# A change to a kernel

A Trainium2 kernel in raw Bass. Each change is traced through the code before it is run; then its result is given, and at the end why.

## The inputs

The reference program's inputs, by name, type and shape:

~~~text
x: float32 [32, 128, 128]
ctx_512: float32 [32, 128, 64]
g_xattn: float32 [1]
g_ffn: float32 [1]
L0_xattn_Wq: float32 [128, 1024]
L0_xattn_Wk: float32 [64, 1024]
L0_xattn_Wv: float32 [64, 1024]
L0_xattn_Wo: float32 [1024, 128]
L0_xattn_bo: float32 [128]
L0_ffn_gate_w: float32 [32, 128]
L0_ffn_gate_bias: float32 [32]
L0_ffn_expert_gate: float32 [32, 64, 128]
L0_ffn_expert_up: float32 [32, 64, 128]
L0_ffn_expert_down: float32 [32, 128, 64]
L0_ffn_shared_gate: float32 [128, 128]
L0_ffn_shared_up: float32 [128, 128]
L0_ffn_shared_down: float32 [128, 128]
~~~

## The kernel

This version passes the check below. Parts that the changes do not touch are left out, as marked.

~~~python
from contextlib import ExitStack
import concourse.bass as bass
from concourse import mybir
F32 = mybir.dt.float32
F32R = mybir.dt.float32r
BF16 = mybir.dt.bfloat16
I32 = mybir.dt.int32
ACT = mybir.ActivationFunctionType
ALU = mybir.AluOpType
AX_X = mybir.AxisListType.X
P = 128
NB = 32
D = 128
HEADS, HD, CD = 16, 64, 64
PAIRS = HEADS // 2
CB = 4
NCH = NB // CB
CT = CB * P
NE, EI = 32, 64
GROUPS, GE = 4, 8
GROUPS_TAKEN = 2
UNITS = NE // 2 + 1
FW = UNITS * P
WCOLS = 3 * FW
WSTEP = WCOLS // NB
SCALE = float(HD) ** -0.5
ROUTED_SCALING = 2.5
EPS = 1e-5
LOWEST, PICKED = -1.0e30, 3.0e38
GUESS_SCALE = 1.36 * 2.0 ** -66
NEWTON_STEPS = 3
RSTD_LEVELS = 3 + 3 * NEWTON_STEPS
RSTD_STEPS = RSTD_LEVELS + 1
ROUTE_STEPS = 48
WARM_UP, GAP_1, GAP_2, GAP_3 = 5, 1, 3, 1
LAG = 4
SLOTS = 6
ROUTE_FROM, ROUTE_PLACES = 2 * 3 + 1, 21
HIDS = 5
UPS = 3
WBC_SLOTS = 4
WBC_GROUPS = (UNITS - 1) // 2
WEIGHTS_AT = 14
X2_AT = 15
LN_AT = {0: range(0, 8), 1: range(8, RSTD_LEVELS)}
AHEAD = 2
STATS_AT = {2: (2,), 3: (3,), 4: (4,), 5: (5,), 6: (6, 7)}
NB_SEAM = (NCH - 2) * CB
SEAM = {4: (1, 4), 5: (4, 9), 6: (9, 15), 7: (15, 21)}
LATE = {NB - 2: 3, NB - 1: 8}
NORM_AT = {(4, 1): ((NB - 1, 0),), (5, 1): ((NB - 1, 1),)}
def build(nc, x, ctx_nat, ctx_t, g_xattn, g_ffn, wq_t, wk_t, wv_t, wo, bo, router_t, router_bias, experts, out):
    with ExitStack() as stack:
        def sb(name, shape, dt=F32):
            return stack.enter_context(nc.sbuf_tensor(name, shape, dt))
        def sem(name):
            return stack.enter_context(nc.semaphore(name))
        def raw(ap):
            return ap.bitcast(F32)
        def flat(ap, n):
            return ap.rearrange({3: "p a b -> p (a b)", 4: "p a b c -> p (a b c)"}[n])
# ... lines 62 to 65 left out
        gates = sb("gates", [P, 2])
        tanh_g = sb("tanh_g", [P, 2])
        bo_bc = sb("bo_bc", [P, D])
        bo_gated = sb("bo_gated", [P, D])
        area = sb("area", [P, 6, 1024])
        wq_pair, wk_diag, wv_diag, wo_pair = (
            area[:, i, :].rearrange("p (h n) -> p h n", h=PAIRS) for i in range(4))
        probs_t = area[:, 0:2, :].rearrange("p a n -> p (a n)").rearrange("p (k h n) -> p k h n", k=4, h=4)
# ... lines 74 to 77 left out
        result, y_t = tokens[:, 2 + HIDS, :], tokens[:, 3 + HIDS, :]
        a_hi = sb("a_hi", [P, PAIRS, P], F32R)
        a_lo = sb("a_lo", [P, PAIRS, P], F32R)
        c_pair = sb("c_pair", [P, PAIRS, D])
        ctx_keys = sb("ctx_keys", [P, CB, 3 * CD])
        u_odd = sb("u_odd", [P, 2, 2, CT])
# ... lines 84 to 109 left out
        x2t = sb("x2t", [P, CT])
        x2t_hi = sb("x2t_hi", [P, 2, CT], F32R)
        x2t_lo = sb("x2t_lo", [P, 2, CT], F32R)
        spare = sb("spare", [P, 2 * CB * NE])
        silu_low, risen = spare[:, 0:CB * NE], spare[:, CB * NE:2 * CB * NE]
        ln_large = spare[:, 0:8 * NB_SEAM].rearrange("p (k n) -> p k n", k=8)
        top_in_group = silu_low.rearrange("p (b g k) -> p b g k", b=CB, g=GROUPS)
        group_score = sb("group_score", [P, CB, GROUPS + 6])
        group_pick = sb("group_pick", [P, CB, 8])
        group_mask = sb("group_mask", [P, CB, GROUPS])
        masked = sb("masked", [P, CB, NE])
        expert_top = sb("expert_top", [P, CB, 8])
        expert_left = sb("expert_left", [P, CB, NE])
        weight = sb("weight", [P, CB, NE])
        weight_inv = sb("weight_inv", [P, CB])
        weight_rows = sb("weight_rows", [NE, CT])
        wbc = sb("wbc", [P, WBC_SLOTS, 2, CT])
        rows_dram = nc.dram_tensor("rows_dram", (NCH, NE, CT), F32, kind="Internal").ap()
        inverse_dram = nc.dram_tensor("inverse_dram", (2, 2, 2 * CT), F32, kind="Internal").ap()
        bank = [stack.enter_context(nc.psum_tensor(f"bank{i}", [P, 512], F32)) for i in range(8)]
        scores_ps, st_ps, u_ps, ut_ps, small_ps = bank[0:2], bank[2:4], bank[4:6], bank[6], bank[7]
        early_ps = ((bank[6:8], bank[4:6]), (bank[0:2], bank[4:6]))
        gate_ps, up_ps, route_ps, y_ps, misc_ps = bank[0:2], bank[2:5], bank[5], bank[6], bank[7]
        x_in = [sem("x_in0"), sem("x_in1")]
        wqk_in, wvo_in, small_in, router_in = sem("wqk_in"), sem("wvo_in"), sem("small_in"), sem("router_in")
        keys_in = [sem(f"keys_in{b}") for b in range(CB)]
        raw_in = [sem(f"raw_in{b}") for b in range(CB)]
        wraw_in = [sem("wraw_in0"), sem("wraw_in1")]
        maxrow_in = [sem("maxrow_in0"), sem("maxrow_in1")]
        result_free = sem("result_free")
        zeroed, const_step, const_ready = sem("zeroed"), sem("const_step"), sem("const_ready")
        neg_zeroed, neg_ready = sem("neg_zeroed"), sem("neg_ready")
        tanh_ready, bo_ready = sem("tanh_ready"), sem("bo_ready")
        fold_done, ahi_ready, alo_ready, c_ready = (
            sem("fold_done"), sem("ahi_ready"), sem("alo_ready"), sem("c_ready"))
        ln_step, xn_ready = [sem("ln_step"), sem("ln2_step")], sem("xn_ready")
        rstd_step, means_kept = [sem("rstd_step"), sem("rstd2_step")], sem("means_kept")
        xt_done, xhi_ready, xlo_ready = sem("xt_done"), sem("xhi_ready"), sem("xlo_ready")
        g_done, ghi_ready, glo_ready = sem("g_done"), sem("ghi_ready"), sem("glo_ready")
        ctxhi_ready, ctx_ready = sem("ctxhi_ready"), sem("ctx_ready")
        warm_ready = sem("warm_ready")
        waits_passed, loads_begun = sem("waits_passed"), sem("loads_begun")
        wsplit_hi, wsplit_ready = sem("wsplit_hi"), sem("wsplit_ready")
        smax_done, max_ready = sem("smax_done"), sem("max_ready")
        maxt_done, maxt_ready = sem("maxt_done"), sem("maxt_ready")
        st_done, exp_ready = sem("st_done"), sem("exp_ready")
# ... lines 156 to 170 left out
        def wait(eng, s, value):
            if isinstance(value, int) and value <= 0:
                return
            eng.wait_ge(s, value)
        x_dram = x.rearrange("b n d -> n b d")
        out_dram = out.rearrange("b n d -> n b d")
        def pairs_of(h):
            return slice(4 * h, 4 * h + 4)
        def rows(q):
            return slice(q * HD, q * HD + HD)
        def in_chunks(eng, body):
            body(0, True, False)
            with eng.Fori(1, NCH - 1) as c:
                body(c, False, False)
            body(NCH - 1, False, True)
        def in_all_chunks(body):
            for c in range(NCH):
                body(c, c % 2, c == 0, c == NCH - 1)
        def halved(half):
            return slice(half * CT // 2, (half + 1) * CT // 2)
        def routed_at(c, u, offset):
            return c + 1 < NCH and u == offset
# ... lines 193 to 197 left out
        def steps_before(c):
            return ROUTE_STEPS * c + (1 if c > 0 else 0)
        block = stack.enter_context(nc.Block())
        @block.sync
        def _(sp):
            def wait_first(s, value):
                wait(sp, s, value)
                sp.sem_inc(loads_begun, 1)
            def load_keys(b, t):
                sp.dma_start(ctx_keys[:, b, :].rearrange("m (k d) -> m k d", d=CD)[:, 0:3:2, :],
                             ctx_nat[:, bass.ds(t, 1), :].broadcast_to([P, 2, CD])).then_inc(keys_in[b], 16)
            def load_raw(b, tokens):
                sp.dma_start(ctx_raw[:, b, :], ctx_t[:, bass.ds(tokens, P)]).then_inc(raw_in[b], 16)
            def load_weights(slot, cols):
                sp.dma_start(w_raw[:, slot, :], experts[:, bass.ds(cols, WSTEP)]).then_inc(wraw_in[slot], 16)
# ... lines 213 to 223 left out
            def store_inverse(t, parity):
                wait_first(inverse_ready, t + 1)
                sp.dma_start(inverse_dram[parity].rearrange("q (p n) -> (q p) n", n=HEADS), inverse[:, parity, :])\
                    .then_inc(inverse_out, 16)
# ... lines 228 to 234 left out
            def load_diag(diag, w, q, arrived):
                sp.dma_start(diag[rows(q), :, q * CD:q * CD + CD],
                             w.rearrange("(p q r) n -> q r p n", q=2, r=HD)[q]).then_inc(arrived, 16)
            sp.dma_start(x_sb[:, 0:CB, :], x_dram[:, 0:CB, :]).then_inc(x_in[0], 16)
            sp.dma_start(wq_pair, wq_t.rearrange("(p r) n -> r p n", r=P)).then_inc(wqk_in, 16)
            sp.wait_ge(zeroed, 2)
            for q in range(2):
                load_diag(wk_diag, wk_t, q, wqk_in)
            load_raw(0, 0)
            for q in range(2):
                load_diag(wv_diag, wv_t, q, wvo_in)
            sp.dma_start(wo_pair, wo.rearrange("(p r) n -> r p n", r=P)).then_inc(wvo_in, 16)
            for n, g in enumerate((g_xattn, g_ffn)):
                sp.dma_start(gates[:, n:n + 1], g.rearrange("(a n) -> a n", a=1).broadcast_to([P, 1]))\
# ... lines 249 to 263 left out
            def attention(c, first, last):
                for b in range(CB):
                    t = CB * c + b
                    if not (last and b == CB - 1):
                        load_max_row(t + 1, (b + 1) % 2, t - 1)
                    if not (first and b == 0):
                        spread_sums(t - 1, (b - 1) % 2)
                    if not last:
                        wait_first(ctx_ready, t + 1)
                        load_raw(b, (t + CB) * P)
                    if not (last and b >= 2):
                        wait_first(wsplit_ready, t + 1)
                        load_weights(b % 2, (t + 2) * WSTEP)
                    if not (last and b > 0):
                        wait_first(u_done, 4 * t)
                        load_keys((b - 1) % CB, t - 1 + CB)
                    if not (first and b == 0):
                        store_inverse(t - 1, (b - 1) % 2)
                        spread_inverse(t - 1, (b - 1) % 2)
            in_chunks(sp, attention)
            def store_rows(c):
                wait_first(wt_ready, c + 1)
                sp.dma_start(rows_dram[bass.ds(c, 1), :, :].rearrange("a e n -> (a e) n"), weight_rows[:])\
                    .then_inc(rows_out, 16)
# ... lines 288 to 298 left out
            def store_result(c):
                wait_first(result_ready, c + 1)
                sp.dma_start(out_dram[:, bass.ds(c * CB, CB), :], result.rearrange("p (b d) -> p b d", b=CB))\
                    .then_inc(result_free, 16)
# ... lines 303 to 331 left out
        def _(pool):
            nc.gpsimd.memset(wk_diag, 0.0).then_inc(zeroed, 1)
            nc.gpsimd.memset(wv_diag, 0.0).then_inc(zeroed, 1)
            nc.gpsimd.memset(ones_col[:], 1.0).then_inc(const_step, 1)
            nc.gpsimd.memset(ident[:], 0.0).then_inc(const_step, 1)
# ... lines 337 to 362 left out
            def add_bias(t, c):
                pool.wait_ge(xn_ready, CB * (c + 1))
                tile = x_sb[:, bass.ds(t, 1), :].rearrange("p a d -> p (a d)")
                nc.gpsimd.tensor_tensor(tile, tile, bo_gated[:], ALU.add).then_inc(bias_added, 1)
# ... lines 367 to 370 left out
            def x2t_low(c, parity):
                pool.wait_ge(x2hi_ready, c + 1)
                nc.gpsimd.tensor_tensor(x2t_lo[:, parity, :], x2t[:], raw(x2t_hi[:, parity, :]), ALU.subtract)\
                    .then_inc(x2lo_ready, 1)
            def attention(c, first, last):
                for b in range(CB):
                    t = CB * c + b
                    split_weights(b % 2, t, 2 * c + b // 2, NB if last else t + CB)
                    add_bias(t, c)
                    if last and b == 2:
                        x2t_low(0, 0)
                    if not last:
                        split_context(b, t + CB, c + 1)
# ... lines 384 to 397 left out
        def _(act):
            def xt_high(i):
                act.wait_ge(xt_done, i + 1)
                wait(act, g_done, 8 * i)
                nc.scalar.activation(xnt_hi[:], ut_ps[:], ACT.Copy).then_inc(xhi_ready, 1)
            def g_high(g, ring, banks=range(4)):
                for j in banks:
                    act.wait_ge(g_done, 4 * g + j + 1)
                    wait(act, st_done, 8 * g - 8)
                    nc.scalar.activation(g_hi[:, ring, 2 * j:2 * j + 2, :],
                                         bank[j][:].rearrange("p (h n) -> p h n", h=2), ACT.Copy)\
                        .then_inc(ghi_ready, 1)
            def max_out(t, parity, loads_before):
                act.wait_ge(maxt_done, t + 1)
                wait(act, maxrow_in[parity], 32 * loads_before)
                nc.scalar.activation(max_t[:, parity, :], small_ps[0:HEADS, 0:P], ACT.Copy).then_inc(maxt_ready, 1)
            def u_out(t, parity, h, q):
                act.wait_ge(u_done, 4 * t + 2 * h + q + 1)
                wait(act, norm_ready[q], t - 1)
                held = slice(0, CD + 1 if q == 0 else P)
                nc.scalar.activation(u_raw[parity][held, q, h, :], u_ps[q][held, :], ACT.Copy).then_inc(u_ready, 1)
            def x2t_out(c, ps=misc_ps):
                act.wait_ge(xt_done, NCH + c + 1)
                wait(act, x2lo_ready, c)
                nc.scalar.activation(x2t[:], ps[:], ACT.Copy).then_inc(x2t_ready, 1)
            def x2t_high(c, parity):
                act.wait_ge(x2t_ready, c + 1)
                wait(act, up_done, UNITS * (c - 1))
                nc.scalar.activation(x2t_hi[:, parity, :], x2t[:], ACT.Copy).then_inc(x2hi_ready, 1)
            def sigmoid_high(c, ps=route_ps):
                act.wait_ge(logits_done, c + 1)
                nc.scalar.activation(ps[:, 3 * CB * NE:4 * CB * NE], ps[:, 0:CB * NE], ACT.Tanh, scale=0.5).then_inc(sig_ready, 1)
            def sigmoid_low(c, ps=route_ps):
                act.wait_ge(route_step, steps_before(c) + 1)
                nc.scalar.activation(silu_low, ps[:, CB * NE:2 * CB * NE], ACT.Silu if c > 0 else ACT.Exp)\
                    .then_inc(sig_ready, 1)
            for i in range(2):
                act.wait_ge(fold_done, i + 1)
                half = slice(4 * i, 4 * i + 4)
                nc.scalar.activation(a_hi[:, half, :], scores_ps[i][:].rearrange("p (h n) -> p h n", h=4), ACT.Copy,
                                     scale=SCALE).then_inc(ahi_ready, 1)
            xt_high(0)
            act.wait_ge(small_in, 16 * 3)
            nc.scalar.activation(tanh_g[:], gates[:], ACT.Tanh).then_inc(tanh_ready, 1)
            act.wait_ge(tanh_ready, 1)
            nc.scalar.activation(bo_gated[:], bo_bc[:], ACT.Copy, scale=tanh_g[:, 0:1]).then_inc(bo_ready, 1)
            g_high(0, 0)
            for i in range(2):
                act.wait_ge(fold_done, i + 3)
                nc.scalar.activation(c_pair[:, 4 * i:4 * i + 4, :], u_ps[i][:].rearrange("p (h n) -> p h n", h=4),
                                     ACT.Copy, scale=tanh_g[:, 0:1]).then_inc(c_ready, 1)
            g_high(1, 1, range(3))
            max_out(0, 0, 0)
            g_high(1, 1, range(3, 4))
            def exp_of(t, h, q):
                k = 2 * h + q
                act.wait_ge(st_done, 4 * t + k + 1)
                wait(act, u_done, 4 * t + k - 3)
                nc.scalar.activation(probs_t[:, k, :, :], st_ps[q][:].rearrange("p (h n) -> p h n", h=4), ACT.Exp)\
                    .then_inc(exp_ready, 1)
            def attention(c, first, last):
                for b in range(CB):
                    t = CB * c + b
                    exp_of(t, 0, 0)
                    exp_of(t, 0, 1)
                    if not (last and b == CB - 1):
                        max_out(t + 1, (b + 1) % 2, 2 * c + (b - 1) // 2 + 1)
                    if not (first and b == 0):
                        for q in range(2):
                            u_out(t - 1, (b - 1) % 2, 1, q)
                    if last and b == CB - 1:
                        x2t_out(1, scores_ps[1])
                    if not last and b == 1:
                        xt_high(c + 1)
                    if last and b == 1:
                        x2t_high(0, 0)
                    exp_of(t, 1, 0)
                    exp_of(t, 1, 1)
                    if last and b == 1:
                        sigmoid_high(0, ut_ps)
                    u_out(t, b % 2, 0, 0)
                    if b % 2 == 1 and not last:
                        g_high(2 * c + 2 + b // 2, b // 2)
                    u_out(t, b % 2, 0, 1)
                    if last and b == 0:
                        x2t_out(0, ut_ps)
                    if last and b == 1:
                        sigmoid_low(0, ut_ps)
            def weights_out(c, ps=misc_ps):
                act.wait_ge(wt_done, c + 1)
                wait(act, rows_out, 16 * c)
                nc.scalar.activation(weight_rows[:], ps[0:NE, :], ACT.Copy).then_inc(wt_ready, 1)
            in_chunks(act, attention)
            for q in range(2):
                u_out(NB - 1, (NB - 1) % 2, 1, q)
            weights_out(0, y_ps)
            def hidden_high(c, u):
                act.wait_ge(hid_ready, UNITS * c + u + 1)
                wait(act, down_done, free_of(SLOTS, c, u))
                nc.scalar.activation(hid_hi[:, u % SLOTS, :], hid[:, u % HIDS, :], ACT.Copy).then_inc(hidhi_ready, 1)
            def y_out(c, cols=slice(0, CT)):
                act.wait_ge(down_done, UNITS * (c + 1))
                nc.scalar.activation(y_t[:, cols], y_ps[:, cols], ACT.Copy).then_inc(yt_ready, 1)
            def experts_of(c, parity, first, last):
                for u in range(UNITS):
                    act.wait_ge(gate_done, UNITS * c + u + 1)
                    if u == 2:
                        act.wait_ge(hid_ready, UNITS * c + 1)
                    else:
                        wait(act, gated_ready, (UNITS - 1) * c + (u - 2 if u > 0 else 0))
                    nc.scalar.activation(silu_g[:, u % 2, :], gate_ps[u % 2][:], ACT.Silu).then_inc(silu_ready, 1)
                    if u >= 2:
# ... lines 510 to 530 left out
        def _(dve):
            def wait_first(s, value):
                dve.wait_ge(s, value)
                dve.sem_inc(waits_passed, 1)
            def tile_of(t):
                return x_sb[:, bass.ds(t, 1), :].rearrange("p a d -> p (a d)")
# ... lines 537 to 543 left out
            def batch_stats(t, b):
                wait_first(x2_ready, t + 1)
                nc.vector.bn_stats(bn6[:, 1, b, :], tile_of(t)).then_inc(ln_step[1], 1)
            def batch_mean(t, b):
                wait_first(ln_step[1], 2 * t + 1)
                nc.vector.bn_aggr(mean_var_now[:, b, :], bn6[:, 1, b, :]).then_inc(ln_step[1], 1)
            def keep_means(t):
                wait_first(ln_step[1], 2 * t + 2 * CB)
                nc.vector.tensor_copy(mean_var[:, 1, bass.ds(t, CB), :], mean_var_now[:]).then_inc(means_kept, 1)
            def rstd_level(which, n, batches, level):
                width = batches.stop - batches.start
                scratch = ln_small if width <= 2 * CB else ln_large
                v, w, bits, first_guess, odd_guess, even_guess, square, product = (
                    scratch[:, k, 0:width] for k in range(8))
                variance, base, stepped = mean_var[:, which, batches, 1], RSTD_STEPS * n, rstd_step[which]
                i, newton_op = divmod(level - 3, 3)
                if level == 0:
                    if which:
                        dve.wait_ge(means_kept, batches.stop // CB)
                    else:
                        dve.wait_ge(ln_step[0], 2 * batches.stop)
                    nc.vector.tensor_scalar(v, variance, EPS, None, ALU.add).then_inc(stepped, 1)
                    nc.vector.tensor_scalar(w, variance, EPS, -0.5, ALU.add, ALU.mult).then_inc(stepped, 1)
                elif level == 1:
                    dve.wait_ge(stepped, base + 2)
                    nc.vector.tensor_scalar(bits.bitcast(I32), v.bitcast(I32), 1, 0x7fffffff,
                                            ALU.logical_shift_right, ALU.bitwise_xor).then_inc(stepped, 1)
                elif level == 2:
                    dve.wait_ge(stepped, base + 3)
                    nc.vector.tensor_scalar(first_guess, bits, GUESS_SCALE, None, ALU.mult).then_inc(stepped, 1)
                else:
                    guesses = (first_guess, odd_guess, even_guess, rstd[:, which, batches])
                    dve.wait_ge(stepped, base + level + 1)
                    if newton_op == 0:
                        ins = nc.vector.tensor_tensor(square, guesses[i], guesses[i], ALU.mult)
                    elif newton_op == 1:
                        ins = nc.vector.tensor_tensor(product, square, w, ALU.mult)
                    else:
                        ins = nc.vector.scalar_tensor_tensor(guesses[i + 1], product, 1.5, guesses[i], ALU.add, ALU.mult)
                    ins.then_inc(stepped, 1)
            def apply(which, t):
                for b in range(CB):
# ... lines 586 to 588 left out
            def ln_apply(n, t):
                dve.wait_ge(rstd_step[0], RSTD_STEPS * (n + 1 if isinstance(n, int) and n < AHEAD else AHEAD + 1))
                wait(dve, xt_done, n)
                apply(0, t)
            def ln2_apply(n, t):
                dve.wait_ge(rstd_step[1], RSTD_STEPS * (1 if t < NB_SEAM else 2))
                wait(dve, xt_done, NCH + n)
                apply(1, t)
            def xt_low(i):
                dve.wait_ge(xhi_ready, i + 1)
                nc.vector.tensor_tensor(xnt_lo[:], ut_ps[:], raw(xnt_hi[:]), ALU.subtract).then_inc(xlo_ready, 1)
            def g_low(g, ring, banks=range(4)):
                for j in banks:
                    dve.wait_ge(ghi_ready, 4 * g + j + 1)
                    nc.vector.tensor_tensor(g_lo[:, ring, 2 * j:2 * j + 2, :],
                                            bank[j][:].rearrange("p (h n) -> p h n", h=2),
                                            raw(g_hi[:, ring, 2 * j:2 * j + 2, :]), ALU.subtract)\
                        .then_inc(glo_ready, 1)
            def take_max(t, parity, h, q, ps=scores_ps):
                dve.wait_ge(smax_done, 4 * t + 2 * h + q + 1)
                wait(dve, maxt_done, t - 1)
                first = q * PAIRS + 4 * h
                nc.vector.tensor_reduce(row_max[:, parity, first:first + 4],
                                        ps[q][:].rearrange("p (h m) -> p h m", h=4), AX_X, ALU.max)\
                    .then_inc(max_ready, 1)
            def invert(t, parity):
                dve.wait_ge(sums_in, 32 * t + 32)
                wait(dve, inverse_out, 16 * (t - 1))
                nc.vector.reciprocal(inverse[:, parity, :], sums[:, parity, :]).then_inc(inverse_ready, 1)
            def normalise(t, parity, q):
                dve.wait_ge(inverse_in, 32 * t + 32)
                wait(dve, attn_done, t - 1)
                nc.vector.tensor_tensor(u_t[rows(q), parity, :, :].rearrange("p i n -> p (i n)"),
                                        u_raw[parity][rows(q), q, :, :].rearrange("p h n -> p (h n)"),
                                        inverse_bc[rows(q), :, :].rearrange("p h n -> p (h n)"), ALU.mult)\
                    .then_inc(norm_ready[q], 1)
            def residual(t, projected=small_ps[:, D:2 * D]):
                dve.wait_ge(bias_added, t + 1)
                dve.wait_ge(attn_done, t + 1)
                tile = x_sb[:, bass.ds(t, 1), :].rearrange("p a d -> p (a d)")
                nc.vector.tensor_tensor(tile, projected, tile, ALU.add).then_inc(x2_ready, 1)
            def step(ins):
                ins.then_inc(route_step, 1)
                counted[0] += 1
            def so_far(c, alone=False):
                (wait_first if alone else dve.wait_ge)(route_step, steps_before(c) + counted[0])
            counted = [0]
            routed = [route_ps]
            def quarter(i):
                return routed[0][:, i * CB * NE:(i + 1) * CB * NE]
            def group_top():
                return quarter(1)[:, 0:CB * 8].rearrange("p (b k) -> p b k", k=8)
            def group_left():
                return quarter(1)[:, CB * 8:CB * (8 + GROUPS + 6)].rearrange("p (b k) -> p b k", k=GROUPS + 6)
            def weight_sum(i):
                return quarter(1)[:, CB * 24 + i * CB:CB * 24 + (i + 1) * CB]
            def by_tile(ap):
                return ap.rearrange("p (b e) -> p b e", e=NE)
            def logits_below(c, ps=route_ps):
                counted[0], routed[0] = 0, ps
                dve.wait_ge(sig_ready, 2 * c + 1)
                step(nc.vector.tensor_scalar(quarter(1), quarter(0), -1.0, None, ALU.min))
# ... lines 651 to 657 left out
            def sigmoid_low(c):
                so_far(c)
                step(nc.vector.tensor_tensor(quarter(1), silu_low, quarter(1), ALU.mult))
            def sigmoid_rise(c):
                so_far(c)
                step(nc.vector.tensor_tensor(risen, risen, quarter(1), ALU.subtract))
            def sigmoid_risen(c):
                so_far(c)
                step(nc.vector.scalar_tensor_tensor(risen, quarter(0), -1.0, risen, ALU.is_gt, ALU.mult))
            def scores_of(c):
                so_far(c)
                step(nc.vector.tensor_tensor(quarter(2), quarter(1), risen, ALU.add))
            def choices(c):
                so_far(c)
                step(nc.vector.tensor_tensor(by_tile(quarter(3)), by_tile(quarter(2)),
                                             bias_bc[:].unsqueeze(1).broadcast_to([P, CB, NE]), ALU.add))
            def best_in_groups(c):
                so_far(c, alone=True)
                for i in range(CB):
                    for g in range(GROUPS):
# ... lines 678 to 682 left out
            def best_groups(c):
                so_far(c, alone=True)
                for i in range(CB):
                    step(nc.vector.max(group_top()[:, i, :], group_score[:, i, :]))
            def take_groups(c):
                so_far(c)
                step(nc.vector.tensor_copy(group_pick[:, :, 0:GROUPS_TAKEN], group_top()[:, :, 0:GROUPS_TAKEN]))
            def mark_groups(c):
                so_far(c, alone=True)
                for i in range(CB):
                    step(nc.vector.match_replace(group_left()[:, i, :], group_pick[:, i, :], group_score[:, i, :], PICKED))
            def mask_groups(c):
                so_far(c)
                step(nc.vector.tensor_scalar(group_mask[:], group_left()[:, :, 0:GROUPS], PICKED, None, ALU.is_equal))
# ... lines 697 to 702 left out
            def best_experts(c):
                so_far(c, alone=True)
                for i in range(CB):
                    step(nc.vector.max(expert_top[:, i, :], masked[:, i, :]))
            def mark_experts(c):
                so_far(c, alone=True)
                for i in range(CB):
                    step(nc.vector.match_replace(expert_left[:, i, :], expert_top[:, i, :], masked[:, i, :], PICKED))
# ... lines 711 to 714 left out
            def picked_sum(c):
                so_far(c)
                step(nc.vector.tensor_reduce(weight_sum(0), by_tile(quarter(0)), AX_X, ALU.add))
            def picked_guard(c):
                so_far(c)
                step(nc.vector.tensor_scalar(weight_sum(1), weight_sum(0), 1e-20, None, ALU.add))
            def picked_inverse(c):
                so_far(c)
                step(nc.vector.reciprocal(weight_inv[:], weight_sum(1)))
# ... lines 724 to 726 left out
                wait(dve, wt_done, c)
                nc.vector.scalar_tensor_tensor(weight[:], by_tile(quarter(0)), ROUTED_SCALING,
                                               weight_inv[:].unsqueeze(2).broadcast_to([P, CB, NE]),
                                               ALU.mult, ALU.mult).then_inc(weight_ready, 1)
            route_levels = (
                logits_below, sigmoid_high, sigmoid_low, sigmoid_rise, sigmoid_risen, scores_of, choices,
                best_in_groups, group_scores, best_groups, take_groups, mark_groups, mask_groups, mask_experts,
                best_experts, mark_experts, picked_scores, picked_sum, picked_guard, picked_inverse, weights_of)
            def route_chunk_0(a, b):
                for level in route_levels[a:b]:
                    level(0)
            nc.vector.memset(c_pair[:, 0:4, :], 0.0).then_inc(warm_ready, 1)
            nc.vector.memset(raw(neg_ones[:]), 0.0).then_inc(neg_zeroed, 1)
            dve.wait_ge(neg_zeroed, 1)
            for q in range(2):
                nc.vector.memset(raw(neg_ones[q * HD:q * HD + 1, :]), -1.0).then_inc(neg_ready, 1)
            dve.wait_ge(x_in[0], 16)
            chunk_stats(0)
            for level in range(RSTD_LEVELS):
                rstd_level(0, 0, slice(0, CB), level)
            ln_apply(0, 0)
            for i in range(2):
                dve.wait_ge(ahi_ready, i + 1)
                half = slice(4 * i, 4 * i + 4)
                nc.vector.scalar_tensor_tensor(a_lo[:, half, :], scores_ps[i][:].rearrange("p (h n) -> p h n", h=4), SCALE,
                                               raw(a_hi[:, half, :]), ALU.mult, ALU.subtract).then_inc(alo_ready, 1)
            xt_low(0)
            g_low(0, 0)
            for h in range(2):
                for q in range(2):
                    take_max(0, 0, h, q, early_ps[0][h])
            g_low(1, 1)
            for h in range(2):
                for q in range(2):
                    take_max(1, 1, h, q, early_ps[1][h])
            dve.wait_ge(router_in, 32)
            dve.wait_ge(x_in[1], 16)
            dve.wait_ge(const_ready, 6)
            chunk_stats(1)
            def attention(c, first, last):
                for b in range(CB):
                    t = CB * c + b
                    for h in range(2):
                        step_of_chunk = 2 * b + h
                        if not (last and b >= 2):
                            for q in range(2):
                                take_max(t + 2, b % 2, h, q)
                        if h == 0 and not first:
                            batch_stats(t - CB, b)
                        if h == 1:
                            if not (first and b == 0):
                                invert(t - 1, (b - 1) % 2)
                            if not (first and b < 2):
                                normalise(t - 2, b % 2, 1)
                        if step_of_chunk == 2 and first:
                            ln_apply(1, CB)
                        if first:
                            for n in STATS_AT.get(step_of_chunk, ()):
                                chunk_stats(n)
                        if h == 1 and b % 2 == 1 and not last:
                            g_low(2 * c + 2 + b // 2, b // 2)
                        if h == 1:
                            if not (first and b < 3):
                                residual(t - 3)
                            if not first:
                                batch_mean(t - CB, b)
                                if b == CB - 1:
                                    keep_means(t - b - CB)
                        if first:
                            for level in LN_AT.get(step_of_chunk, ()):
                                rstd_level(0, 1, slice(CB, 2 * CB), level)
                        elif not last and step_of_chunk == 1:
                            ln_apply(c + 1, t - b + CB)
                        if last:
                            if step_of_chunk == 0:
                                for level in range(RSTD_LEVELS):
                                    rstd_level(1, 0, slice(0, NB_SEAM), level)
                                ln2_apply(0, 0)
                            if step_of_chunk == 4:
                                ln2_apply(1, CB)
                            if step_of_chunk in SEAM:
                                route_chunk_0(*SEAM[step_of_chunk])
                        if h == 0 and not (first and b < 2):
                            normalise(t - 2, b % 2, 0)
                        if step_of_chunk == 2 and not last:
                            xt_low(c + 1)
                        if step_of_chunk == 3 and last:
                            route_levels[0](0, ut_ps)
                        if first and step_of_chunk == 7:
                            for level in range(RSTD_LEVELS):
                                rstd_level(0, 2, slice(2 * CB, NB), level)
            in_chunks(dve, attention)
            residual(NB - 3)
            normalise(NB - 2, (NB - 2) % 2, 0)
            invert(NB - 1, (NB - 1) % 2)
            normalise(NB - 2, (NB - 2) % 2, 1)
            def levels_at(c, parity, u, place, first, last):
                if first:
                    for t, q in NORM_AT.get((u, place), ()):
                        normalise(t, t % 2, q)
                if first and place == 1:
                    for t, at in LATE.items():
                        if u == at:
                            residual(t, misc_ps[:, 0:D])
# ... lines 831 to 843 left out
                if not last and 0 <= at < places:
                    for level in route_levels[1 + at * levels // places:1 + (at + 1) * levels // places]:
                        level(c + 1)
            def result_of(c, half=None):
                cols, batches = slice(0, CT), slice(CB * c, CB * c + CB)
                if half is not None:
                    cols, batches = halved(half), slice(CB * c + half * CB // 2, CB * c + (half + 1) * CB // 2)
                dve.wait_ge(y_done, c + 1 + (half or 0))
                dve.wait_ge(result_free, 16 * c + 16)
                nc.vector.scalar_tensor_tensor(
                    result[:, cols], (route_ps if half else misc_ps)[:, cols], tanh_g[:, 1:2],
                    x_sb[:, batches, :].rearrange("p b d -> p (b d)"), ALU.mult, ALU.add)\
                    .then_inc(result_ready, 1)
# ... lines 857 to 893 left out
            for i in range(2):
                result_of(NCH - 1, i)
        @block.tensor
        def _(pe):
            def split_product(ps, w, x, start=True, stop=True):
                (wh, wl), (xh, xl) = w, x
                nc.tensor.matmul(ps, wh, xh, start=start, stop=False)
                nc.tensor.matmul(ps, wl, xh, start=False, stop=False)
                return nc.tensor.matmul(ps, wh, xl, start=False, stop=stop)
            def transpose_norm(n, ps):
                pe.wait_ge(xn_ready, CB * n + CB)
                for i in range(CB):
                    ins = nc.tensor.transpose(ps[:, i * P:(i + 1) * P], xn[:, i, :], ident[:])
                ins.then_inc(xt_done, 1)
            def g_project(ring, chunk, bank_free):
                pe.wait_ge(xlo_ready, chunk + 1)
                for j in range(4):
                    s, value = bank_free[j // 2]
                    wait(pe, s, value + j % 2)
                    if j % 2 == 0:
                        pe.wait_ge(alo_ready, j // 2 + 1)
                    for i in range(2):
                        p = 2 * j + i
                        cols = slice(ring * 2 * P, (ring + 1) * 2 * P)
                        ins = split_product(bank[j][:, i * 2 * P:(i + 1) * 2 * P],
                                            (a_hi[:, p, :], a_lo[:, p, :]), (xnt_hi[:, cols], xnt_lo[:, cols]))
                    ins.then_inc(g_done, 1)
            def max_scores(t, b, nth, h, ps=scores_ps):
                pe.wait_ge(ghi_ready, 4 * nth + 2 * h + 2)
                if ps is scores_ps:
                    if b % 2 == 0 and h == 0:
                        pe.wait_ge(glo_ready, 4 * nth + 2)
                    wait(pe, max_ready, 4 * t + 2 * h)
                pe.wait_ge(ctx_ready, t + 1)
                cols = slice((b % 2) * P, (b % 2 + 1) * P)
                for i in range(4):
                    for q in range(2):
                        ins = nc.tensor.matmul(ps[q][:, i * P:(i + 1) * P],
                                               g_hi[rows(q), (b // 2) % 2, 4 * h + i, cols], ctx_hi[rows(q), b % CB, :],
                                               start=True, stop=True)
                        if i == 3:
                            ins.then_inc(smax_done, 1)
            def transpose_max(t, parity):
                pe.wait_ge(max_ready, 4 * t + 4)
                wait(pe, x2_ready, t - 4)
                wait(pe, maxt_ready, t)
                nc.tensor.transpose(small_ps[0:HEADS, 0:P], row_max[:, parity, :], ident[:]).then_inc(maxt_done, 1)
            def scores(t, b, nth, h, loads, projections):
                if h == 0:
# ... lines 943 to 946 left out
                for q in range(2):
                    nc.tensor.matmul(st_ps[q][:], ctx_hi[rows(q), b, :], g_hi[rows(q), b // 2, pairs_of(h), cols],
                                     start=True, stop=False)
                for q in range(2):
                    nc.tensor.matmul(st_ps[q][:], ctx_lo[rows(q), b, :], g_hi[rows(q), b // 2, pairs_of(h), cols],
                                     start=False, stop=False)
                for q in range(2):
                    nc.tensor.matmul(st_ps[q][:], ctx_hi[rows(q), b, :], g_lo[rows(q), b // 2, pairs_of(h), cols],
                                     start=False, stop=False)
                for q in range(2):
                    nc.tensor.matmul(st_ps[q][:], neg_ones[rows(q), :], max_rows[rows(q), b % 2, pairs_of(h), :],
                                     start=False, stop=True).then_inc(st_done, 1)
            def weigh(t, b, h, q, loads):
                k = 2 * h + q
                pe.wait_ge(exp_ready, 4 * t + k + 1)
                wait(pe, u_ready, 4 * t + k - 1)
                if k == 0:
                    pe.wait_ge(keys_in[b], 16 * loads)
                keys = ctx_keys[:, b, 0:CD + 1] if q == 0 else ctx_keys[:, b, CD:3 * CD]
                nc.tensor.matmul(u_ps[q][0:CD + 1 if q == 0 else P, :], keys,
                                 probs_t[:, k, :, :].rearrange("p i n -> p (i n)"), start=True, stop=True).then_inc(u_done, 1)
            def route(c, ps):
                pe.wait_ge(x2t_ready, c + 1)
                for i in range(CB):
                    ins = nc.tensor.matmul(ps[:, i * NE:(i + 1) * NE], x2t[:, i * P:(i + 1) * P], router_w[:],
                                           start=True, stop=True)
                ins.then_inc(logits_done, 1)
            def transpose_weights(c, ps):
                pe.wait_ge(weight_ready, c + 1)
                for i in range(CB):
                    ins = nc.tensor.transpose(ps[0:NE, i * P:(i + 1) * P], weight[:, i, :], ident[:])
                ins.then_inc(wt_done, 1)
            def project_out(t, parity, maxima, ps=small_ps[:, D:2 * D]):
                for q in range(2):
                    pe.wait_ge(norm_ready[q], t + 1)
                pe.wait_ge(maxt_ready, maxima)
                for p in range(PAIRS):
                    ins = nc.tensor.matmul(ps, u_t[:, parity, p, :], c_pair[:, p, :], start=p == 0, stop=p == PAIRS - 1)
                ins.then_inc(attn_done, 1)
            def fold(left, right, banks):
                for i in range(2):
                    for j in range(4):
                        p = 4 * i + j
                        ins = nc.tensor.matmul(banks[i][:, j * P:(j + 1) * P], left[:, p, :], right[:, p, :],
                                               start=True, stop=True)
                    ins.then_inc(fold_done, 1)
            def keep_busy(products, ps=small_ps):
                for _ in range(products):
                    nc.tensor.matmul(ps[:], c_pair[:, 0, :], c_pair[:, 0:4, :], start=True, stop=True)
            pe.wait_ge(warm_ready, 1)
            keep_busy(WARM_UP)
            pe.wait_ge(wqk_in, 16 * 3)
            fold(wq_pair, wk_diag, scores_ps)
            pe.wait_ge(const_ready, 6)
            transpose_norm(0, ut_ps)
            keep_busy(GAP_1)
            g_project(0, 0, ((glo_ready, -2), (glo_ready, -2)))
            pe.wait_ge(wvo_in, 16 * 3)
            fold(wv_diag, wo_pair, u_ps)
            max_scores(0, 0, 0, 0, early_ps[0][0])
            pe.wait_ge(c_ready, 2)
            max_scores(0, 0, 0, 1, early_ps[0][1])
            g_project(1, 0, ((glo_ready, 1), (glo_ready, 3)))
            transpose_max(0, 0)
            pe.wait_ge(maxt_ready, 1)
            pe.wait_ge(glo_ready, 4 + 2)
            max_scores(1, 1, 0, 0, early_ps[1][0])
            max_scores(1, 1, 0, 1, early_ps[1][1])
            keep_busy(GAP_2)
            def attention(c, first, last):
                for b in range(CB):
                    t = CB * c + b
                    started = not (first and b == 0)
                    if started and not (last and b >= 2):
                        max_scores(t + 2, b + 2, 2 * c + (b + 2) // 2, 0)
                    scores(t, b, 2 * c + b // 2, 0, 2 * c + b // 2 + 1,
                           {0: 2 * c + 2, 2: None if last else 2 * c + 3}.get(b))
                    if not started:
                        max_scores(t + 2, b + 2, 2 * c + (b + 2) // 2, 0)
                    if not (last and b == CB - 1):
                        transpose_max(t + 1, (b + 1) % 2)
                    if not started:
                        keep_busy(GAP_3, ut_ps)
                    if started:
                        for q in range(2):
                            weigh(t - 1, (b - 1) % CB, 1, q, c + (b > 0))
                    if b == 1 and not last:
                        transpose_norm(c + 1, ut_ps)
                    if last and b == 1:
                        route(0, ut_ps)
                    if last and b == CB - 1:
                        pe.wait_ge(max_ready, 4 * NB)
                        transpose_norm(c + 2, scores_ps[1])
                    if last and b == CB - 1:
                        pe.wait_ge(x2_ready, t - 3)
                    if not (first and b < 3):
                        project_out(t - 3, (b + 1) % 2, t + 1 if last and b == CB - 1 else t + 2)
                    if not (last and b >= 2):
                        max_scores(t + 2, b + 2, 2 * c + (b + 2) // 2, 1)
                    scores(t, b, 2 * c + b // 2, 1, 2 * c + b // 2 + 1, None)
                    weigh(t, b, 0, 0, c + 1)
                    if last and b == 0:
                        transpose_norm(c + 1, ut_ps)
                    if b % 2 == 1 and not last:
                        g_project(b // 2, c + 1, ((max_ready, 4 * (t + 2) + 3), (exp_ready, 4 * t + 3)))
                    weigh(t, b, 0, 1, c + 1)
            pe.wait_ge(neg_ready, 2)
# ... lines 1054 to 1060 left out
            def weight_halves(kind, u):
                cols = slice(kind * FW + u * P, kind * FW + (u + 1) * P)
                return w_hi[:, cols], w_lo[:, cols]
            x2_halves = [(x2t_hi[:, i, :], x2t_lo[:, i, :]) for i in range(2)]
            def down(c, u):
# ... lines 1066 to 1072 left out
                split_product(y_ps[:], weight_halves(2, u), (hid_hi[:, u % SLOTS, :], hid_lo[:, u % SLOTS, :]),
                              start=u == 0, stop=u == UNITS - 1).then_inc(down_done, 1)
            def transpose_y(c, half=None):
                pe.wait_ge(yt_ready, c + 1 + (half or 0))
                ps = route_ps if half else misc_ps
                for i in range(CB) if half is None else range(half * CB // 2, (half + 1) * CB // 2):
                    ins = nc.tensor.transpose(ps[:, i * P:(i + 1) * P], y_t[:, i * P:(i + 1) * P], ident[:])
                ins.then_inc(y_done, 1)
            def experts_of(c, parity, first, last):
                for u in range(UNITS):
# ... lines 1083 to 1128 left out
def kernel(x, ctx_512, g_xattn, g_ffn, L0_xattn_Wq, L0_xattn_Wk, L0_xattn_Wv, L0_xattn_Wo, L0_xattn_bo,
# ... lines 1130 to 1136 left out
    def up(w, shared):
        return np.concatenate([np.asarray(shared).T, np.asarray(w).reshape(NE * EI, D).T], axis=1)
# ... lines 1139 to 1143 left out
    arrays = {
        "x": lay(x), "ctx_nat": lay(ctx.transpose(1, 0, 2)), "ctx_t": lay(np.tile(ctx.reshape(NB * P, CD).T, (2, 1))),
# ... lines 1146 to 1151 left out
    ins = [nc.dram_tensor(n, a.shape, F32, kind="ExternalInput").ap() for n, a in arrays.items()]
    out = nc.dram_tensor("out", (NB, P, D), F32, kind="ExternalOutput").ap()
    build(nc, *ins, out)
    r = run_bass_kernel_spmd(nc, [arrays], core_ids=[0])
    return r.results[0]["out"]
~~~

## The check

Each version is built for the chip and then run in the instruction-level simulator with its race detector on. The run must end, and the outputs must be finite and agree with the reference within bounds. A version can fail by a data race, a semaphore race, a deadlock, NaN or inf, wrong values, a read of memory that it has not written, or a refusal by the build. The simulator fills memory that was never written with NaN and refuses most reads of bytes that still belong to an earlier tile. The race detector takes semaphore waits and drains, with what follows from them, as order. Queue order serves between TensorE's matmuls and transposes, except in the row-tile case below; on another engine it does not order a compute instruction's write after an earlier compute instruction's read, whatever the distance. It also counts as data races, when nothing orders them, two engines on one PSUM bank and 32-partition quadrant, reads included; two matmuls from different row tiles of one tiling mode into one bank and quadrant; and two Pool instructions in which different Q7 cores both read or both write the same 16 partitions, the cores being counted from each operand's start partition. A wait on an engine's compute instruction covers its earlier compute instructions. Most reads of SBUF or PSUM bytes last written under another tensor's name are refused, padding included.

## Change 1, to the kernel above

~~~diff
--- before.py
+++ after.py
@@ -32,7 +32,7 @@
 RSTD_LEVELS = 3 + 3 * NEWTON_STEPS
 RSTD_STEPS = RSTD_LEVELS + 1
 ROUTE_STEPS = 48
-WARM_UP, GAP_1, GAP_2, GAP_3 = 5, 1, 3, 1
+WARM_UP, GAP = 5, 1
 LAG = 4
 SLOTS = 6
 ROUTE_FROM, ROUTE_PLACES = 2 * 3 + 1, 21
@@ -431,24 +431,27 @@
                 act.wait_ge(route_step, steps_before(c) + 1)
                 nc.scalar.activation(silu_low, ps[:, CB * NE:2 * CB * NE], ACT.Silu if c > 0 else ACT.Exp)\
                     .then_inc(sig_ready, 1)
-            for i in range(2):
+            def a_high(i):
                 act.wait_ge(fold_done, i + 1)
                 half = slice(4 * i, 4 * i + 4)
                 nc.scalar.activation(a_hi[:, half, :], scores_ps[i][:].rearrange("p (h n) -> p h n", h=4), ACT.Copy,
                                      scale=SCALE).then_inc(ahi_ready, 1)
+            a_high(0)
             xt_high(0)
+            a_high(1)
             act.wait_ge(small_in, 16 * 3)
             nc.scalar.activation(tanh_g[:], gates[:], ACT.Tanh).then_inc(tanh_ready, 1)
             act.wait_ge(tanh_ready, 1)
             nc.scalar.activation(bo_gated[:], bo_bc[:], ACT.Copy, scale=tanh_g[:, 0:1]).then_inc(bo_ready, 1)
             g_high(0, 0)
-            for i in range(2):
-                act.wait_ge(fold_done, i + 3)
-                nc.scalar.activation(c_pair[:, 4 * i:4 * i + 4, :], u_ps[i][:].rearrange("p (h n) -> p h n", h=4),
-                                     ACT.Copy, scale=tanh_g[:, 0:1]).then_inc(c_ready, 1)
             g_high(1, 1, range(3))
             max_out(0, 0, 0)
             g_high(1, 1, range(3, 4))
+            for i in range(2):
+                act.wait_ge(fold_done, i + 3)
+                nc.scalar.activation(c_pair[:, 4 * i:4 * i + 4, :],
+                                     early_ps[0][0][i][:].rearrange("p (h n) -> p h n", h=4),
+                                     ACT.Copy, scale=tanh_g[:, 0:1]).then_inc(c_ready, 1)
             def exp_of(t, h, q):
                 k = 2 * h + q
                 act.wait_ge(st_done, 4 * t + k + 1)
@@ -745,12 +748,14 @@
             for level in range(RSTD_LEVELS):
                 rstd_level(0, 0, slice(0, CB), level)
             ln_apply(0, 0)
-            for i in range(2):
+            def a_low(i):
                 dve.wait_ge(ahi_ready, i + 1)
                 half = slice(4 * i, 4 * i + 4)
                 nc.vector.scalar_tensor_tensor(a_lo[:, half, :], scores_ps[i][:].rearrange("p (h n) -> p h n", h=4), SCALE,
                                                raw(a_hi[:, half, :]), ALU.mult, ALU.subtract).then_inc(alo_ready, 1)
+            a_low(0)
             xt_low(0)
+            a_low(1)
             g_low(0, 0)
             for h in range(2):
                 for q in range(2):
@@ -774,6 +779,8 @@
                         if h == 0 and not first:
                             batch_stats(t - CB, b)
                         if h == 1:
+                            if first and b >= 2:
+                                normalise(t - 2, b % 2, 0)
                             if not (first and b == 0):
                                 invert(t - 1, (b - 1) % 2)
                             if not (first and b < 2):
@@ -806,7 +813,7 @@
                                 ln2_apply(1, CB)
                             if step_of_chunk in SEAM:
                                 route_chunk_0(*SEAM[step_of_chunk])
-                        if h == 0 and not (first and b < 2):
+                        if h == 0 and not first:
                             normalise(t - 2, b % 2, 0)
                         if step_of_chunk == 2 and not last:
                             xt_low(c + 1)
@@ -983,28 +990,23 @@
                 for p in range(PAIRS):
                     ins = nc.tensor.matmul(ps, u_t[:, parity, p, :], c_pair[:, p, :], start=p == 0, stop=p == PAIRS - 1)
                 ins.then_inc(attn_done, 1)
-            def fold(left, right, banks):
-                for i in range(2):
-                    for j in range(4):
-                        p = 4 * i + j
-                        ins = nc.tensor.matmul(banks[i][:, j * P:(j + 1) * P], left[:, p, :], right[:, p, :],
-                                               start=True, stop=True)
-                    ins.then_inc(fold_done, 1)
-            def keep_busy(products, ps=small_ps):
+            def fold(left, right, i, ps):
+                for j in range(4):
+                    p = 4 * i + j
+                    ins = nc.tensor.matmul(ps[:, j * P:(j + 1) * P], left[:, p, :], right[:, p, :], start=True, stop=True)
+                ins.then_inc(fold_done, 1)
+            def keep_busy(products, weights, ps):
                 for _ in range(products):
-                    nc.tensor.matmul(ps[:], c_pair[:, 0, :], c_pair[:, 0:4, :], start=True, stop=True)
+                    nc.tensor.matmul(ps[:], weights[:, 0, :], weights[:, 0:4, :], start=True, stop=True)
             pe.wait_ge(warm_ready, 1)
-            keep_busy(WARM_UP)
+            keep_busy(WARM_UP, c_pair, small_ps)
             pe.wait_ge(wqk_in, 16 * 3)
-            fold(wq_pair, wk_diag, scores_ps)
+            fold(wq_pair, wk_diag, 0, scores_ps[0])
             pe.wait_ge(const_ready, 6)
             transpose_norm(0, ut_ps)
-            keep_busy(GAP_1)
+            fold(wq_pair, wk_diag, 1, scores_ps[1])
             g_project(0, 0, ((glo_ready, -2), (glo_ready, -2)))
-            pe.wait_ge(wvo_in, 16 * 3)
-            fold(wv_diag, wo_pair, u_ps)
             max_scores(0, 0, 0, 0, early_ps[0][0])
-            pe.wait_ge(c_ready, 2)
             max_scores(0, 0, 0, 1, early_ps[0][1])
             g_project(1, 0, ((glo_ready, 1), (glo_ready, 3)))
             transpose_max(0, 0)
@@ -1012,7 +1014,11 @@
             pe.wait_ge(glo_ready, 4 + 2)
             max_scores(1, 1, 0, 0, early_ps[1][0])
             max_scores(1, 1, 0, 1, early_ps[1][1])
-            keep_busy(GAP_2)
+            pe.wait_ge(wvo_in, 16 * 3)
+            pe.wait_ge(max_ready, 2)
+            for i in range(2):
+                fold(wv_diag, wo_pair, i, early_ps[0][0][i])
+            keep_busy(GAP, wo_pair, st_ps[0])
             def attention(c, first, last):
                 for b in range(CB):
                     t = CB * c + b
@@ -1023,10 +1029,12 @@
                            {0: 2 * c + 2, 2: None if last else 2 * c + 3}.get(b))
                     if not started:
                         max_scores(t + 2, b + 2, 2 * c + (b + 2) // 2, 0)
+                    if not started:
+                        pe.wait_ge(c_ready, 2)
                     if not (last and b == CB - 1):
                         transpose_max(t + 1, (b + 1) % 2)
                     if not started:
-                        keep_busy(GAP_3, ut_ps)
+                        keep_busy(GAP, c_pair, ut_ps)
                     if started:
                         for q in range(2):
                             weigh(t - 1, (b - 1) % CB, 1, q, c + (b > 0))
~~~

### Trace

1. The hunks, in order.
 - Constants: `GAP_1, GAP_2, GAP_3` (1, 3, 1) become `GAP` = 1.
 - ScalarE: the `a_hi` loop becomes `a_high(i)`, issued as `a_high(0)`, `xt_high(0)`, `a_high(1)`. It reads banks 0 and 1, with `xt_high` reading bank 6. The `c_pair` copies move after `g_high(1, 1, …)` and `max_out`, and read `early_ps[0][0]` (banks 6, 7) instead of `u_ps` (banks 4, 5).
 - VectorE: `a_low(0)`, `xt_low(0)`, `a_low(1)` replace two `a_lo` steps followed by `xt_low(0)`.
 - VectorE loop: in the first chunk, `normalise(t - 2, b % 2, 0)` for b = 2, 3 moves from h = 0 to h = 1, before `invert`.
 - TensorE helpers: `fold` takes one half and one bank; `keep_busy` takes weights and a bank.
 - TensorE prologue: `fold` half 1 moves behind `transpose_norm(0)`. The wv/wo fold moves behind `max_scores(1, …)` into banks 6 and 7, after `max_ready` 2. A filler product reads `wo_pair` and writes bank 2. The `c_ready` wait leaves the prologue.
 - TensorE loop: the `c_ready` 2 wait is placed before the first `transpose_max`; the `ut_ps` filler reads `c_pair`.

2. Prologue progress. TensorE issues fold 0 (`fold_done` 1), then `transpose_norm(0)`, which waits `xn_ready` 4 and raises `xt_done` to 1, then fold 1 (`fold_done` 2), then `g_project(0, 0)`. `xn_ready` comes from `ln_apply(0, 0)`, which precedes `a_low(0)` on VectorE. ScalarE's `a_high(0)` needs `fold_done` 1, `xt_high(0)` needs `xt_done` 1, and `a_high(1)` needs `fold_done` 2. VectorE then needs `ahi_ready` 1, `xhi_ready` 1 and `ahi_ready` 2. Each producer is issued before its consumer needs it, so no cycle shows here.

3. Bank 1 in `g_project(0, 0, ((glo_ready, -2), (glo_ready, -2)))`. Question: what holds the write of bank 1 behind the readers of fold half 1?
 - Writer of the old data: `fold(wq_pair, wk_diag, 1, scores_ps[1])`, where `scores_ps[1]` is bank 1.
 - Readers: `a_high(1)` on ScalarE and `a_low(1)` on VectorE, both through `scores_ps[i][:]`.
 - Overwriter: `g_project` with j = 1, through `bank[j]`.
 The function first waits `xlo_ready` 1. `xlo_ready` comes from `xt_low(0)`, which now stands between `a_low(0)` and `a_low(1)`, so the wait covers `a_low(0)` only.
 At j = 0, `wait(pe, glo_ready, -2)` returns at once, since the helper skips values ≤ 0; `pe.wait_ge(alo_ready, 1)` follows. That covers bank 0.
 At j = 1, the value is -2 + 1 = -1 and is skipped. The `alo_ready` wait sits under `if j % 2 == 0`, so none is made. Six products per p, for p = 2 and 3, then write bank 1 with no wait.
 At j = 2, `alo_ready` 2 is waited, which is after bank 1 has been overwritten.

4. Could another chain order that write? `a_high(1)` is behind `xt_high(0)` on ScalarE, while TensorE's wait reaches `xhi_ready` 1 through `xt_low(0)`; that proves `xt_high(0)` finished, not `a_high(1)`. In the kernel above, both `a_low` steps preceded `xt_low(0)`, so the `xlo_ready` wait covered both. The reorder removes that cover. Two readers, `a_high(1)` and `a_low(1)`, are therefore unordered against the TensorE write of bank 1, on all four quadrants. The Trainium skill's PSUM page states that the hardware does not arbitrate a TensorE write against a ScalarE or VectorE access of one bank and quadrant, but raises a collision. It is also a write-after-read hazard: `a_lo` half 1 may be formed from `g_project` results.

5. The filler on bank 2: `keep_busy(GAP, wo_pair, st_ps[0])`. Bank 2 was written by `g_project(1, 0, …)` at j = 2 and is read by `g_high` and `g_low` of group 1. ScalarE's read is covered: `max_out(0, 0, 0)` follows `g_high(1, 1, range(3))`, and TensorE waits `maxt_ready` 1. On VectorE, `g_low(0, 0)` gives `glo_ready` 4, then group 1 gives 5, 6, 7, 8 for j = 0 to 3. TensorE waits `glo_ready` 4 + 2 = 6, so j = 2 (value 7) is not covered. `max_scores(1, 1, 0, …)` waits `ghi_ready` 2 and 4 and `ctx_ready` 2; `early_ps[1][0]` is a separate slice object, so the `ps is scores_ps` branch is skipped. The new `max_ready` 2 is met by `take_max(0, …)`, before `g_low(1, 1)`. `scores` has unseen lines, but it is issued after this filler and cannot guard it. A second unordered pair stands: TensorE writing bank 2 against VectorE reading it.

6. The wv/wo fold into banks 6 and 7. Bank 6 last holds `max_scores(0, …, h = 0)`, q = 0, read by `take_max`; `max_ready` 2 closes it, and the earlier `transpose_max(0, 0)` had already waited 4. Bank 7 also holds the transposed maxima, read by `max_out`; `maxt_ready` 1 closes it. The ScalarE copies wait `fold_done` 3 and 4, the numbers of the moved halves. The next writer of bank 7 is `transpose_max(1, 1)`, which follows `c_ready` 2, and so does the bank 6 filler. These accesses close.

7. `c_pair` and the operands. The warm-up products read `c_pair` before `fold_done` 3, which precedes the ScalarE overwrite. The loop filler reads it after `c_ready` 2. `wo_pair` is SBUF float32 loaded under `wvo_in` 48, waited just above its first read; the product is 512 columns, one bank. Whether hidden lines alias `area` rows 2 and 3 is not visible.

8. The moved `normalise`. For t = 2, b = 2 it now runs before `invert(1, 1)` and `normalise(0, 0, 1)`. It waits `inverse_in` for t = 0, from sums inverted at t = 1. `project_out(0, …)` first runs at t = 3, and `residual(0)` at b = 3, h = 1. Printed lines show no cycle; `spread_sums` and `spread_inverse` are partly unseen.

9. Weighing. The missing order on bank 1 (step 3) comes first and is in the printed lines on every schedule, since no semaphore lies between `a_high(1)` or `a_low(1)` and the j = 1 products. Timing makes an actual overlap likely too: TensorE needs only j = 0's products before it, while ScalarE and VectorE each still have one step. The bank 2 filler is a second, later fault of the same kind. Wrong `a_lo` values could follow, but the detector should report the race first. The forecast is a data race on bank 1.

Verdict before the run: it fails with a data race (chance of passing: 3 in 100).

### Result

The version failed with a data race.

~~~text
PsumBankConflict: PSUM bank conflict (core 0): PE WRITE(bank1) and the earlier Activation READ(bank1) both use PSUM bank 1, partitions 0-31, and nothing orders them: the earlier instruction is Activation instruction #3 and engine PE is only synchronized with Activation instructions through #2.
Prior Instruction I-1536 : ACT Activation wait:S[fold_done]>=2 out=[dt.float32r@a_hi_set+512:[[1024, 128], [1, 512]]] in=[dt.float32@bank1_set:[[512, 128], [1, 512]], 0, 0.125, 0] func=ActivationFunctionType.Copy  update:S[ahi_ready]++1
Current Instruction I-5529 :  PE Matmult out=[dt.float32@bank1_set:[[512, 128], [1, 256]]] in=[dt.float32r@xnt_hi_set:[[512, 128], [1, 256]], dt.float32r@a_hi_set+256:[[1024, 128], [1, 128]]] start_tensor_calc=True stop_tensor_calc=False tile_size=(128, 128) tile_position=(0, 0) 
~~~

## Trying a fix

Steps 3 and 4 found it: Activation instruction #3 is the read by `a_high(1)`, while PE is synchronized only through #2, `xt_high(0)`. The repair needs `alo_ready` 2 before j = 1 writes bank 1. The bank 2 filler of step 5 likewise needs `glo_ready` 7.

~~~diff
--- before.py
+++ after.py
@@ -918,6 +918,6 @@
                     s, value = bank_free[j // 2]
                     wait(pe, s, value + j % 2)
-                    if j % 2 == 0:
-                        pe.wait_ge(alo_ready, j // 2 + 1)
+                    if j < 2:
+                        pe.wait_ge(alo_ready, j + 1)
                     for i in range(2):
                         p = 2 * j + i
@@ -1019,4 +1019,5 @@
             for i in range(2):
                 fold(wv_diag, wo_pair, i, early_ps[0][0][i])
+            pe.wait_ge(glo_ready, 4 + 3)
             keep_busy(GAP, wo_pair, st_ps[0])
             def attention(c, first, last):
~~~

`alo_ready` 2 implies that `a_low(1)` has read bank 1 and, through `ahi_ready` 2, that `a_high(1)` has too; both need only the already issued fold. `glo_ready` 7 closes VectorE's read of bank 2, with no cycle in the printed prologue. The remaining risks are the full-array filler followed by row-tiled scores in bank 2, hidden aliases of `wo_pair`, and the moved `normalise` against unseen waits. A pass is likelier than not. Chance of passing: 80 in 100.

The patched version passed the check.

The run confirms that the two waits together pass; neither was tested alone, and the patched version was not run on a chip. It cures the fault and keeps the new issue order and the filler. It gives up the overlap of j = 1 with `a_low(1)`, and of the filler with `g_low`'s read of bank 2. By the code, issuing `a_low(1)` before `xt_low(0)` would also serve for bank 1; it was not run. "need only the already issued fold" leaves out `xt_high(0)` and `xt_low(0)`, which stand before `a_high(1)` and `a_low(1)`; the opening `xlo_ready` 1 wait has already covered both, so no cycle arises.

## Why change 1 failed

The deciding rule stands in the check and the message: two engines on one bank and quadrant need an order. Before the change both `a_low` steps preceded `xt_low(0)`, so the opening `xlo_ready` 1 wait covered both readers of bank 1.

A chip is exposed too: the code has no order, and the Trainium skill's PSUM page says such a collision is not arbitrated, raises an error and corrupts reads. No run shows it on a chip.

The trace in hindsight. The forecast was right, and step 3 decided it. Step 3 has one false count: "Six products per p"; `split_product` issues three, so p = 2 and 3 give six in all.

The result settles the bank 1 pair with `a_high(1)`. The same hazard with `a_low(1)` follows from the code; the message does not name it.

Step 5's second fault is sound by the printed lines: `glo_ready` 6 does not cover j = 2 of `g_low(1, 1)`, value 7. No run reported that pair; the patched version keeps the filler behind `glo_ready` 7.

Step 9's "likely" overlap in time is a guess. Steps 7 and 8 leave aliasing and the unseen spread functions open; the patched version keeps both places and passed.

To carry over. When steps are reordered so that one stands behind a wait's producer instead of before it, recheck each wait that covered it only through queue order, and evaluate skipped waits per bank, here at j = 1.
